# A change to a kernel

A Trainium2 kernel in raw Bass. Each change is traced through the code before it is run; then its result is given, and at the end why.

## The inputs

The reference program's inputs, by name, type and shape:

~~~text
L0_attn_x: float32 [4, 2048, 256]
L0_attn_w_q: float32 [256, 256]
L0_attn_w_k: float32 [256, 256]
L0_attn_w_v: float32 [256, 256]
L0_attn_w_o: float32 [256, 256]
L0_attn_b_o: float32 [256]
L0_ffn_gate_w: float32 [8, 256]
L0_ffn_gate_b: float32 [8]
L0_ffn_w1: float32 [8, 512, 256]
L0_ffn_b1: float32 [8, 512]
L0_ffn_w3: float32 [8, 512, 256]
L0_ffn_b3: float32 [8, 512]
L0_ffn_w2: float32 [8, 256, 256]
L0_ffn_b2: float32 [8, 256]
L0_ffn_sw1: float32 [512, 256]
L0_ffn_sb1: float32 [512]
L0_ffn_sw3: float32 [512, 256]
L0_ffn_sb3: float32 [512]
L0_ffn_sw2: float32 [256, 256]
L0_ffn_sb2: float32 [256]
~~~

## The kernel

This version passes the check below. Parts that the changes do not touch are left out, as marked.

~~~python
from contextlib import ExitStack
import numpy as np
import concourse.bass as bass
from concourse import mybir
P = 128
B, SEQ, D = 4, 2048, 256
T = B * SEQ
H, HD = 16, 16
PREFIX = (224 // 16) ** 2
E, F = 8, 256
KT = D // P
CH = 512
TPC = CH // P
NCH = T // CH
BCH = SEQ // CH
NT = T // P
TEAM = 4
TEAMS = H // TEAM
EPS = 1e-5
ALPHA, LIMIT = 1.702, 7.0
Q_SLOTS = (0, 0, 1)
K_SLOTS = (0, 1, 0)
SROWS = len(Q_SLOTS) * HD
GUARD = 2
KROWS = SROWS + GUARD
STRIP = 64
MASKED = -1.0e38
VA_W = 32
STRIP_W = 32
GREATEST = 3.0e38
ROUTED = 2 * T // CH + E - 1
# ... lines 32 to 34 left out
RW = D + LINE
# ... lines 36 to 52 left out
class Phase:
    def __init__(self, nc, ctx, name):
        self.nc, self.ctx, self.name = nc, ctx, name
        self.sems = []
        ctx.callback(self.end)
    def end(self):
        if self.sems:
            self.nc.clear_and_free_semaphores(self.sems)
            self.nc.all_engine_barrier()
    def sb(self, name, shape, dt=F32):
        return self.ctx.enter_context(self.nc.sbuf_tensor(f"{self.name}_{name}", shape, dt))
    def sb2(self, name, shape, dt=F32):
        return [self.sb(f"{name}{s}", shape, dt) for s in range(2)]
    def ps(self, name, shape):
        return self.ctx.enter_context(self.nc.psum_tensor(f"{self.name}_{name}", shape, F32))
    def sem(self, name):
        self.sems.append(self.nc.alloc_semaphore(f"{self.name}_{name}"))
        return self.sems[-1]
    def sem2(self, name):
        return [self.sem(f"{name}{s}") for s in range(2)]
# ... lines 73 to 99 left out
def bcast(ap, at, shape):
    return ap.unsqueeze(at).broadcast_to(shape)
def chunks_in(ap, count):
    return ap[:, 0:count * TPC * D].rearrange("p (c j d) -> p c j d", c=count, j=TPC)
def build(nc, x, w_attn, w_gate, b_o, gate_b, w_experts, out):
    def dram(name, shape, dt=F32):
        return nc.dram_tensor(name, shape, dt, kind="Internal").ap()
    qk_parts = dram("qk_parts", (NCH, 2, 2, D, CH))
    v_scr = dram("v_scr", (NCH, TEAMS, P, TPC * TEAM * HD))
    guard = dram("guard", (B, TEAMS, TEAM, GUARD, SEQ))
# ... lines 110 to 112 left out
    sums = dram("sums", (T + CH, D))
    rows_in = dram("rows_in", (ROUTED * CH, RW))
    x_ch = x.rearrange("b (c j p) d -> (b c) p j d", j=TPC, p=P)
    out_ch = out.rearrange("b (c p j) d -> (b c) p j d", j=TPC, p=P)
    ctx_ch = ctx_scr.rearrange("(c j p) d -> c p j d", j=TPC, p=P)
# ... lines 118 to 122 left out
    with ExitStack() as whole:
        keep = Phase(nc, whole, "keep")
        ident = keep.sb("ident", [P, P])
        power = keep.sb("power", [P, TPC])
        minus_one = keep.sb("minus_one", [P, TPC])
        heads_of = keep.sb("heads_of", [P, STRIP_W], BF16)
        norms = keep.sb("norms", [P, NCH])
        gw = keep.sb("gw", [P, KT, E])
        tails = keep.sb("tails", [P, NT, TAIL])
        own = keep.sb("own", [P, ROUTED, E])
# ... lines 133 to 136 left out
        x_loaded = [keep.sem(f"rows{b}_loaded") for b in range(RING)]
        w_loaded = keep.sem2("weights_loaded")
        with ExitStack() as first_half:
# ... lines 140 to 147 stand in the diff
                out_bias = out_first.sb("bias", [P, D])
                out_loaded = out_first.sem("loaded")
# ... lines 150 to 156 stand in the diff
                    def load_first(sp):
                        sp.dma_start(first_rows[:, :, 0:D], tok_ch[0]).then_inc(x_loaded[0], 16)
                        sp.dma_start(first_weights[:], w_experts[E]).then_inc(w_loaded[0], 16)
# ... lines 160 to 219 stand in the diff
    dve.wait_ge(stats_done[s], (n + 1) * TPC)
    dve.sem_inc(stats_seen, 1)
    for j in range(TPC):
        nc.vector.bn_aggr(mv[:, j], stats[:, j]).then_inc(mv_done[s], 1)
def inverse_roots(nc, pool, power, s, mv, std, rstd, mv_done, mv_seen, std_done, rstd_done, k):
# ... lines 225 to 228 left out
    nc.gpsimd.tensor_tensor(rstd[s][:], std[s][:], power[:], ALU.pow).then_inc(rstd_done[s], 1)
def offsets(nc, pool, minus_one, s, mv, negated, rstd, shift, negated_done, rstd_done, shift_done, k):
    nc.gpsimd.tensor_tensor(negated[s][:], mv[s][:, :, 0], minus_one[:], ALU.mult).then_inc(negated_done[s], 1)
# ... lines 232 to 234 left out
def transposes(nc, psum, src, ident):
    for k in range(KT):
        for j in range(TPC):
            last = nc.tensor.transpose(psum[:, k, j * P:(j + 1) * P], src[:, j, k * P:(k + 1) * P], ident[:])
    return last
PARTS3 = ((0, 0), (0, 1), (1, 0))
def product(nc, psum, left, right, lsl, rsl):
    steps = [(k, a, b) for k in range(KT) for a, b in PARTS3]
    for i, (k, a, b) in enumerate(steps):
# ... lines 244 to 253 stand in the diff
        std = ph.sb2("std", [P, TPC])
        rstd = ph.sb2("rstd", [P, TPC])
# ... lines 256 to 264 stand in the diff
        stats_done, mv_done = ph.sem2("stats_done"), ph.sem2("mv_done")
        stats_seen, mv_seen = ph.sem("stats_seen"), ph.sem("mv_seen")
        std_done, rstd_done = ph.sem2("std_done"), ph.sem2("rstd_done")
        negated_done, shift_done = ph.sem2("negated_done"), ph.sem2("shift_done")
        turned, xt_done, lo_done = ph.sem2("x_turned"), ph.sem2("xt_hi_done"), ph.sem2("xt_lo_done")
        q_done, v_done = ph.sem2("qk_product_done"), ph.sem2("v_product_done")
# ... lines 271 to 277 stand in the diff
            @block.sync
            def _(sp):
                def load(n, s):
# ... lines 281 to 292 stand in the diff
                        sp.wait_ge(q_lo[s], n * 2 + side + 1)
                        for part in range(2):
                            sp.dma_start(
                                qk_parts[chunk_of(n, s), side, part].rearrange("a (h r) t -> r (a h) t", r=P),
                                qk[s][:, part, 2 * side:2 * side + 2, :].bitcast(F32)).then_inc(qk_stored[s], 16)
                    sp.wait_ge(v_copied[s], n + 1)
                    sp.dma_start(v_scr[chunk_of(n, s)].rearrange("a q p w -> p (a q) w"),
# ... lines 300 to 314 stand in the diff
                    pe.wait_ge(x_normed[s], n * TPC + TPC)
                    if s == 1:
                        pe.wait_ge(lo_done[0], n + 1)
                        pe.wait_ge(bounded[1], n)
                    else:
                        pe.wait_ge(lo_done[1], n)
                        pe.wait_ge(bounded[0], n)
                    transposes(nc, psT, xn[s], ident).then_inc(turned[s], 1)
                def norm_sums(n, s):
                    pe.wait_ge(squared[s], n * 2 + 2)
                    for m in range(4):
                        strip = slice(m * STRIP_W, (m + 1) * STRIP_W)
                        last = nc.tensor.matmul(psT[strip, 0, :], heads_of[:], square[:, m], start=True, stop=True,
                                                skip_group_check=True)
# ... lines 329 to 335 stand in the diff
                            norm_sums(*prv)
                        if s == 1:
                            pe.wait_ge(squared[0], n * 2 + side + 1)
                        else:
                            pe.wait_ge(squared[1], n * 2)
                        for m in range(2):
                            at = (2 * side + m) * P
                            last = product(nc, psP[side][:, m * CH:(m + 1) * CH], wqkv, xt[s],
                                           slice(at, at + P), slice(0, CH))
                        last.then_inc(q_done[s], 1)
                    if nxt is not None:
                        turn(*nxt)
# ... lines 348 to 355 left out
                    if nxt is None:
                        norm_sums(n, s)
                in_pairs(pe, NCH, step)
            @block.scalar
            def _(act):
                def hi(n, s):
                    act.wait_ge(turned[s], n + 1)
                    nc.scalar.activation(xt[s][0][:], psT[:], ACT.Copy).then_inc(xt_done[s], 1)
                def normalize(n, s):
                    act.wait_ge(shift_done[s], n + 1)
                    act.wait_ge(turned[s], n)
# ... lines 367 to 376 stand in the diff
                    prod = [psP[side][:].rearrange("p (m t) -> p m t", m=2) for side in range(2)]
                    for side in range(2):
                        act.wait_ge(q_done[s], n * 2 + side + 1)
                        nc.scalar.activation(qk[s][:, 0, 2 * side:2 * side + 2], prod[side], ACT.Copy)\
                            .then_inc(q_hi[s], 1)
                    if nxt is not None:
                        hi(*nxt)
                    if prv is not None:
                        act.wait_ge(summed[prv[1]], prv[0] + 1)
                    for side in range(2):
                        act.wait_ge(q_lo[s], n * 2 + side + 1)
                        nc.scalar.activation(square[:, 2 * side:2 * side + 2], prod[side], ACT.Square)\
                            .then_inc(squared[s], 1)
                in_pairs(act, NCH, step)
            @block.vector
            def _(dve):
                V = nc.vector
                def measure(n, s):
                    dve.wait_ge(x_loaded[s], n * 16 + 16)
                    dve.wait_ge(shift_done[s], n)
                    stats_of(nc, dve, xin[s], stats[s], mv[s], n, s, stats_done, stats_seen, mv_done)
                def lo(n, s):
                    dve.wait_ge(xt_done[s], n + 1)
                    V.tensor_tensor(xt[s][1][:], psT[:], xt[s][0][:].bitcast(F32), ALU.subtract)\
                        .then_inc(lo_done[s], 1)
                def bound(n, s):
# ... lines 403 to 413 stand in the diff
                        dve.wait_ge(q_hi[s], n * 2 + side + 1)
                        V.tensor_tensor(qk[s][:, 1, 2 * side:2 * side + 2],
                                        psP[side][:].rearrange("p (m t) -> p m t", m=2),
                                        qk[s][:, 0, 2 * side:2 * side + 2].bitcast(F32), ALU.subtract)\
                            .then_inc(q_lo[s], 1)
                    if nxt is not None:
                        lo(*nxt)
                    if after(n):
                        measure(n + 1, s)
                    dve.wait_ge(v_stored[s], n * 16)
                    dve.wait_ge(v_done[s], n + 1)
                    V.tensor_copy(va[s][:], psP[2][:].rearrange("p (j q w) -> p q j w", j=TPC, q=TEAMS)).then_inc(v_copied[s], 1)
                    if nxt is None:
# ... lines 427 to 433 stand in the diff
        row = ph.sb("row", [1, P])
        bounds = ph.sb("bounds", [1, P // 2])
        bound = ph.sb("bound", [1, 1])
        flagf = ph.sb("flagf", [1, 1])
        flag = ph.sb("flag", [1, 1], I32)
        qs = ph.sb("qs", [SROWS, SEQ], F32R)
        ks = ph.sb("ks", [SROWS, SEQ], F32R)
# ... lines 441 to 443 left out
        top = ph.sb("top", [P, SEQ // P])
        minus = ph.sb("minus", [P, SEQ // P])
# ... lines 446 to 448 left out
        zeroed, made = ph.sem("masks_zeroed"), ph.sem("masks_made")
        step, row_turned = ph.sem("bound_steps"), ph.sem("row_turned")
        loaded, scored, tops, negated = (ph.sem(n) for n in ("head_loaded", "scores_ready", "maxima", "negated"))
        minus_turned, cut, stored = (ph.sem(n) for n in ("maxima_turned", "parts_cut", "parts_stored"))
        HEADS = B * H
        QT = SEQ // P
        LOADS = 2 * len(Q_SLOTS)
        def all_heads(eng, head):
            needed = eng.value_load(flag[0:1, 0:1], min_val=0, max_val=1)
            with eng.If(needed > 0):
                with eng.Fori(0, B) as b:
                    with eng.Fori(0, TEAMS) as team:
                        for h in range(TEAM):
# ... lines 462 to 467 stand in the diff
                V = nc.vector
                V.tensor_reduce(greatest[:], norms[:], AX_X, ALU.max).then_inc(step, 1)
                dve.wait_ge(row_turned, 1)
                V.tensor_copy(row[:], pst[0:1, :]).then_inc(step, 1)
                dve.wait_ge(step, 2)
                V.tensor_tensor(bounds[:], row[:, 0:P // 2], row[:, P // 2:], ALU.mult).then_inc(step, 1)
                dve.wait_ge(step, 3)
                V.tensor_reduce(bound[:], bounds[:], AX_X, ALU.max).then_inc(step, 1)
                dve.wait_ge(step, 4)
                V.tensor_scalar(flagf[:], bound[:], SAFE * SAFE * HD, None, ALU.is_gt).then_inc(step, 1)
                dve.wait_ge(step, 5)
                V.tensor_copy(flag[:], flagf[:]).then_inc(step, 1)
            @block.tensor
            def _(pe):
                pe.wait_ge(step, 1)
# ... lines 483 to 495 stand in the diff
                pool.wait_ge(zeroed, 3)
                nc.gpsimd.affine_select(out=identb[:], in_=identb[:], compare_op=ALU.not_equal, fill=1.0,
                                        base=0, pattern=[[-1, P]], channel_multiplier=1).then_inc(made, 1)
                left = PREFIX - P
                nc.gpsimd.affine_select(out=tri[:], in_=tri[:], compare_op=ALU.is_ge, fill=MASKED,
                                        base=0, pattern=[[-1, P]], channel_multiplier=1).then_inc(made, 1)
                nc.gpsimd.affine_select(out=pre[:, left:], in_=pre[:, left:], compare_op=ALU.is_ge, fill=MASKED,
                                        base=-left, pattern=[[-1, P - left]], channel_multiplier=1)\
                    .then_inc(made, 1)
        with nc.Block() as block:
            @block.sync
            def _(sp):
                sp.sem_inc(stored, 1)
                def head(b, team, h, n):
                    sp.wait_ge(scored, n * QT + 1)
                    for side, buf, slots in ((0, qs, Q_SLOTS), (1, ks, K_SLOTS)):
                        for i, p in enumerate(slots):
                            sp.dma_start(
                                buf[i * HD:(i + 1) * HD].bitcast(F32).rearrange("r (c t) -> r c t", c=BCH),
                                qk_parts[bass.ds(b * BCH, BCH), side, p, bass.ds(team * TEAM * HD + h * HD, HD), :]
                                .rearrange("c r t -> r c t")).then_inc(loaded, 16)
                all_heads(sp, head)
            @block.tensor
            def _(pe):
                pe.sem_inc(scored, 1)
                def head(b, team, h, n):
                    pe.wait_ge(loaded, (n + 1) * 16 * LOADS)
                    for t in range(QT):
                        keys = max((t + 1) * P, PREFIX)
                        masked = (t + 1) * P > PREFIX
                        pe.wait_ge(tops, n * QT + t + 1)
                        for c in range(0, keys, CH):
                            end = min(c + CH, keys)
                            diagonal = masked and end == keys
                            last = nc.tensor.matmul(pss[:, c:end], qs[:, t * P:(t + 1) * P], ks[:, c:end],
                                                    start=True, stop=not diagonal)
                            if diagonal:
                                mask = pre if t * P < PREFIX else tri
                                last = nc.tensor.matmul(pss[:, keys - P:keys], identb[:], mask[:],
                                                        start=False, stop=True)
                        last.then_inc(scored, 1)
                    pe.wait_ge(negated, n + 1)
                    nc.tensor.transpose(pst[0:QT, :], minus[:], ident[:]).then_inc(minus_turned, 1)
                all_heads(pe, head)
            @block.vector
            def _(dve):
                V = nc.vector
                dve.sem_inc(tops, 1)
                def head(b, team, h, n):
                    for t in range(QT):
                        keys = max((t + 1) * P, PREFIX)
                        dve.wait_ge(scored, n * QT + t + 2)
                        V.tensor_reduce(top[:, t:t + 1], pss[:, 0:keys], AX_X, ALU.max).then_inc(tops, 1)
                    dve.wait_ge(tops, n * QT + QT + 1)
                    V.tensor_scalar(minus[:], top[:], -1.0, None, ALU.mult).then_inc(negated, 1)
                    dve.wait_ge(minus_turned, n + 1)
                    dve.wait_ge(stored, n * 16 * GUARD + 1)
                    V.tensor_copy(part[:, 0], pst[0:QT, :]).then_inc(cut, 1)
                    dve.wait_ge(cut, n * GUARD + 1)
                    V.tensor_tensor(part[:, 1], pst[0:QT, :], part[:, 0].bitcast(F32), ALU.subtract).then_inc(cut, 1)
                all_heads(dve, head)
            @block.scalar
            def _(act):
                def head(b, team, h, n):
                    act.wait_ge(cut, n * GUARD + GUARD)
                    for g in range(GUARD):
                        act.dma_start(guard[bass.ds(b, 1), bass.ds(team, 1), h, g].rearrange(
                            "a q (t p) -> t (a q p)", p=P), part[:, g].bitcast(F32)).then_inc(stored, 16)
                all_heads(act, head)
# ... lines 565 to 579 left out
HALVES = TEAM // 2
PLACE = 24
SBUFS = 3
PBUFS = 4
# ... lines 584 to 600 left out
for u in RING_UNITS:
    HALF_ORDER += [(u, half) for half in range(HALVES)]
# ... lines 603 to 607 left out
USED_AT = {u: at + 1 for at, u in enumerate(VALUE_ORDER)}
HALF_AT = {uh: e for e, uh in enumerate(HALF_ORDER)}
EXPED_AT = {uh: at + 1 for at, uh in enumerate(uh for uh in HALF_ORDER if not late(uh[0]))}
VECTOR_AT = {uh: at for at, uh in enumerate(uh for uh in HALF_ORDER if late(uh[0]))}
LOG2E = 1.4426950408889634
LOWEST = -126.0
# ... lines 614 to 622 stand in the diff
        ones = ph.sb("ones", [GUARD, CH])
        ones_made, ones_set = ph.sem("ones_made"), ph.sem("ones_set")
        first = [ph.sem(f"first_team_loaded{c}") for c in range(BCH)]
        loaded = ph.sem2("heads_loaded")
        FIRST_LOADS = 2 * 2 * len(Q_SLOTS) + 1
        LOADS = 2 * TEAM * len(Q_SLOTS) + 1 + 2
        def load_parts(eng, team, cols, done, side):
            s, b, at = team % 2, team // TEAMS, team % TEAMS * TEAM * HD
            chunks = slice(b * BCH + cols.start, b * BCH + cols.stop)
            width = slice(cols.start * CH, cols.stop * CH)
            for i, part in enumerate((Q_SLOTS, K_SLOTS)[side]):
                rows = qk_parts[chunks, side, part, at:at + TEAM * HD, :].rearrange(
                    "c (g h r) t -> h r g c t", g=HALVES, h=2)
                for h in range(2):
                    to = (qs, ks)[side][s][h * STRIP + i * HD:h * STRIP + (i + 1) * HD, :, width].bitcast(F32)
                    if cols.stop - cols.start == 1:
                        eng.dma_start(to, rows[h, :, :, 0]).then_inc(done, 16)
                    else:
                        for g in range(HALVES):
                            eng.dma_start(to[:, g].rearrange("r (c t) -> r c t", t=CH), rows[h, :, g])\
                                .then_inc(done, 16)
        def load_values(eng, team, cols, done):
            chunks = slice(team // TEAMS * BCH + cols.start, team // TEAMS * BCH + cols.stop)
            eng.dma_start(vin[team % 2][:, cols.start * TPC:cols.stop * TPC].rearrange("p (c j) w -> p c (j w)", j=TPC),
                          v_scr[chunks, team % TEAMS].rearrange("c p w -> p c w")).then_inc(done, 16)
        def load_heads(eng, team, cols, done):
# ... lines 649 to 675 stand in the diff
        tri = ph.sb("tri", [P, P])
        pre = ph.sb("pre", [P, 2 * P])
        ZR = 12
# ... lines 679 to 682 left out
        zeros = ph.sb("zeros", [P, ZR, RW])
# ... lines 684 to 687 left out
        made, filled = ph.sem("masks_made"), ph.sem("masks_filled")
        cleared, placed = ph.sem("values_cleared"), ph.sem("values_placed")
        scored, exped, masked, used = (ph.sem(n) for n in ("scores_ready", "probs_ready", "probs_masked", "probs_used"))
        late_read, late_step, late_done = ph.sem("late_scores_read"), ph.sem2("late_steps"), ph.sem("late_probs_ready")
        o_copied, o_turned = ph.sem("out_copied"), ph.sem("out_turned")
        inverted, c_done = ph.sem("denominators_inverted"), ph.sem("context_done")
        stored = ph.sem2("context_stored")
# ... lines 695 to 712 left out
        def wait_probs_free(eng, u):
            if u in RING_OF:
                if RING_OF[u] >= PBUFS:
                    eng.wait_ge(used, USED_AT[RING_UNITS[RING_OF[u] - PBUFS]])
            elif late(u - NU):
                eng.wait_ge(used, USED_AT[u - NU])
        def wait_probs_ready(eng, u):
            for half in range(HALVES):
                if (u, half) in EXPED_AT:
                    eng.wait_ge(exped, EXPED_AT[u, half])
                else:
                    eng.wait_ge(late_done, VECTOR_AT[u, half] + 1)
        def wait_scores_read(eng, e):
            if e >= 0:
                if HALF_ORDER[e] in EXPED_AT:
# ... lines 728 to 739 stand in the diff
        with nc.Block() as block:
            @block.gpsimd
            def _(pool):
# ... lines 743 to 746 left out
                nc.gpsimd.affine_select(out=pre[:, 0:P + left], in_=pre[:, 0:P + left], compare_op=ALU.is_gt, fill=0.0,
                                        base=left, pattern=[[0, P + left]], channel_multiplier=-1).then_inc(made, 1)
                nc.gpsimd.affine_select(out=pre[:, P + left:], in_=pre[:, P + left:], compare_op=ALU.is_ge,
                                        fill=0.0, base=left, pattern=[[1, P - left]],
                                        channel_multiplier=-1).then_inc(made, 1)
                nc.gpsimd.affine_select(out=tri[:], in_=tri[:], compare_op=ALU.is_ge, fill=0.0,
                                        base=0, pattern=[[1, P]], channel_multiplier=-1).then_inc(made, 1)
                nc.gpsimd.memset(zeros[:], 0.0).then_inc(z_made, 1)
                nc.gpsimd.iota(spare[:], pattern=[[1, ZR]], base=0, channel_multiplier=ZR).then_inc(z_made, 1)
# ... lines 756 to 761 left out
                for s in range(2):
                    pool.wait_ge(stored[s], ALL_TEAMS * BCH // 2 * 16)
            @block.sync
            def _(sp):
# ... lines 766 to 783 left out
                sp.wait_ge(stored[0], ((TEAMS - 1) * BCH // 2 + 1) * 16)
# ... lines 785 to 788 left out
            def _(pe):
                pe.wait_ge(ones_set, 4 * 16)
                def scores(u, halves):
# ... lines 792 to 794 left out
                    if i == 0:
                        pe.wait_ge(loaded[s], loads_by(team) * 16)
                    if team == 0 and blocks[0][0] == 0:
                        pe.wait_ge(first[c], FIRST_LOADS * 16)
                    for half in halves:
                        e = HALF_AT[u, half]
                        wait_scores_read(pe, e - SBUFS)
                        for kt, q0, at in blocks:
                            for h in range(2):
                                rows = slice(h * STRIP, h * STRIP + KROWS)
# ... lines 805 to 809 left out
                def values(u):
# ... lines 811 to 816 left out
                    if blocks[0][0] == 0:
                        pe.wait_ge(placed, c + 1 if team == 0 else BCH + team)
# ... lines 819 to 832 left out
                for r in range(len(RING_UNITS) + TURN):
                    if r < len(RING_UNITS):
                        u = RING_UNITS[r]
                        scores(u, range(HALVES))
# ... lines 837 to 840 left out
                    if 0 <= r - VALUES < len(RING_UNITS):
                        u = RING_UNITS[r - VALUES]
                        values(u)
                        if late_of(u) and u % NU == LATE_USED:
# ... lines 845 to 851 stand in the diff
                    for half in range(HALVES):
                        e = HALF_AT[u, half]
                        act.wait_ge(scored, e + 1)
                        nc.scalar.activation(probs_of(u)[:, half * 2:half * 2 + 2, start:],
                                             pss[e % SBUFS][:, :, start:], ACT.Exp, scale=HD ** -0.5)\
                            .then_inc(exped, 1)
            @block.vector
            def _(dve):
                V = nc.vector
                def place(team, cols):
# ... lines 862 to 864 left out
                    else:
                        dve.wait_ge(loaded[s], loads_by(team) * 16)
                        wait_from_one(dve, used, (team - 1) * NU)
                    tiles = slice(cols.start * TPC, cols.stop * TPC)
                    V.tensor_copy(va[s][:, tiles].rearrange("p t (h w) -> p (t h) w", w=VA_W)[:, :, 1:1 + HD],
                                  vin[s][:, tiles].rearrange("p t (h d) -> p (t h) d", d=HD)).then_inc(placed, 1)
                def clear(s):
                    V.memset(va[s][:], 0.0).then_inc(cleared, 1)
# ... lines 873 to 888 left out
                def power_of(u, half, side, stage):
                    f, p, to = frac[side], poly[side], probs_of(u)[:, half * 2:half * 2 + 2]
# ... lines 891 to 913 left out
                    else:
                        V.scalar_tensor_tensor(to, p[:], 1.0, to, ALU.add, ALU.mult).then_inc(late_done, 1)
# ... lines 916 to 929 left out
                dve.wait_ge(made, 3)
# ... lines 931 to 957 left out
def attention_out(nc, ident, power, minus_one, wo, gw, x_ch, ctx_ch, x1_scr, tok_ch, logits,
                  first_cin, bias, first_loaded):
    with ExitStack() as ctx:
        ph = Phase(nc, ctx, "out")
        cin = [first_cin, ph.sb("cin", [P, TPC, D])]
        xin = ph.sb2("xin", [P, TPC, D])
# ... lines 964 to 1022 left out
            def _(pool):
                def roots(i, c):
                    n, s = divmod(c, 2)
                    inverse_roots(nc, pool, power, s, mv[i], std[i], rstd[i], mv_done[i], mv_seen, std_done[i],
                                  rstd_done[i], n)
                    offsets(nc, pool, minus_one, s, mv[i], negated[i], rstd[i], shift[i], negated_done[i],
                            rstd_done[i], shift_done[i], n)
                for k in range(STEPS):
                    if chunk(k - ADD):
                        roots(1, k - ADD)
                    if chunk(k - PROJECT):
                        roots(0, k - PROJECT)
# ... lines 1035 to 1149 left out
def route(nc, ident, gate_b, logits, tails, own, slot, expert_of, load_first):
    with ExitStack() as ctx:
        ph = Phase(nc, ctx, "route")
# ... lines 1153 to 1166 left out
        before = ph.sb("before", [P, P])
        ones = ph.sb("ones", [P, NT])
# ... lines 1169 to 1177 left out
        base = ph.sb("base", [P, E])
# ... lines 1179 to 1184 left out
        made, zeroed, loaded = ph.sem("made"), ph.sem("zeroed"), ph.sem("loaded")
        step, exped, counted = ph.sem("vector_steps"), ph.sem("exp_done"), ph.sem("counted")
        shift = CH.bit_length() - 1
        with nc.Block() as block:
            @block.sync
            def _(sp):
                sp.dma_start(gb[:], bcast(gate_b, 0, [P, E])).then_inc(loaded, 16)
                load_first(sp)
            @block.gpsimd
            def _(pool):
                nc.gpsimd.memset(ones[:], 1.0).then_inc(made, 1)
                nc.gpsimd.memset(onesq[:], 1.0).then_inc(zeroed, 1)
                nc.gpsimd.iota(lane[:], pattern=[[1, E]], base=0, channel_multiplier=0,
                               allow_small_or_imprecise_dtypes=True).then_inc(made, 1)
                nc.gpsimd.iota(chunk0[:], pattern=[[CH, ROUTED]], base=0, channel_multiplier=0,
                               allow_small_or_imprecise_dtypes=True).then_inc(made, 1)
                nc.gpsimd.memset(past[:, :, 0:1], 1.0).then_inc(made, 1)
                nc.gpsimd.iota(tails[:, :, 0].rearrange("p (c j) -> p c j", j=TPC),
                               pattern=[[CH, NCH], [1, TPC]], base=0, channel_multiplier=TPC,
                               allow_small_or_imprecise_dtypes=True).then_inc(made, 1)
                pool.wait_ge(zeroed, 1)
                nc.gpsimd.affine_select(out=before[:], in_=onesq[:], compare_op=ALU.is_gt, fill=0.0,
                                        base=0, pattern=[[1, P]], channel_multiplier=-1).then_inc(made, 1)
            @block.scalar
            def _(act):
                act.wait_ge(step, 2)
                nc.scalar.activation(ex[:], ex[:], ACT.Exp).then_inc(exped, 1)
            @block.tensor
            def _(pe):
                pe.wait_ge(made, 6)
                pe.wait_ge(step, BOTH_STEP)
                nc.tensor.matmul(psp[:].rearrange("p t e -> p (t e)"), before[:],
                                 both[:].rearrange("p t e -> p (t e)"), start=True, stop=True).then_inc(counted, 1)
                nc.tensor.matmul(pst[:].rearrange("p t e -> p (t e)"), onesq[:],
                                 both[:].rearrange("p t e -> p (t e)"), start=True, stop=True).then_inc(counted, 1)
# ... lines 1220 to 1278 left out
        ph = Phase(nc, ctx, "moe")
        wraw = [first_raw, ph.sb("wraw", [P, WROW])]
        w = [[ph.sb(f"w{s}_{h}", [P, WM], F32R) for h in ("hi", "lo")] for s in range(2)]
        ring = [first_rows] + [ph.sb(f"rows{b}", [P, TPC, RW]) for b in range(1, RING)]
# ... lines 1283 to 1298 left out
        whole = {p: ph.sb(f"acc{p}", [P, 2, TPC, D])[:] for p in range(3)}
        whole.update({4 + i: chunks_in(wraw[i][:], 2) for i in range(2)})
        whole[6] = chunks_in(u[:].rearrange("p f t -> p (f t)"), 2)
# ... lines 1302 to 1319 left out
        w_hi, w_lo, w_bias = (ph.sem2(n) for n in ("weights_hi", "weights_lo", "biases_copied"))
# ... lines 1321 to 1783 left out
~~~

## The check

Each version is built for the chip and then run in the instruction-level simulator with its race detector on. The run must end, and the outputs must be finite and agree with the reference within bounds. A version can fail by a data race, a semaphore race, a deadlock, NaN or inf, wrong values, a read of memory that it has not written, or a refusal by the build. The simulator fills memory that was never written with NaN and refuses most reads of bytes that still belong to an earlier tile. The race detector takes semaphore waits and drains, with what follows from them, as order. Queue order serves between TensorE's matmuls and transposes, except in the row-tile case below; on another engine it does not order a compute instruction's write after an earlier compute instruction's read, whatever the distance. It also counts as data races, when nothing orders them, two engines on one PSUM bank and 32-partition quadrant, reads included; two matmuls from different row tiles of one tiling mode into one bank and quadrant; and two Pool instructions in which different Q7 cores both read or both write the same 16 partitions, the cores being counted from each operand's start partition. A wait on an engine's compute instruction covers its earlier compute instructions. Most reads of SBUF or PSUM bytes last written under another tensor's name are refused, padding included.

## Change 1, to the kernel above

~~~diff
--- before.py
+++ after.py
@@ -140,8 +140,9 @@
             weights = Phase(nc, first_half, "weights")
             wo = [weights.sb(f"wo_{h}", [P, KT, D], F32R) for h in ("hi", "lo")]
             wqkv = [weights.sb(f"wqkv_{h}", [P, KT, 3 * D], F32R) for h in ("hi", "lo")]
-            prepare(nc, ident, power, minus_one, heads_of, wqkv, wo, gw, w_attn, w_gate, guard)
-            project(nc, ident, power, minus_one, heads_of, norms, wqkv, x_ch, qk_parts, v_scr)
+            qk_stored, v_stored = weights.sem2("qk_stored"), weights.sem2("v_stored")
+            project(nc, ident, power, minus_one, heads_of, norms, wqkv, wo, gw, w_attn, w_gate, guard, x_ch,
+                    qk_parts, v_scr, qk_stored, v_stored)
             with ExitStack() as between:
                 out_first = Phase(nc, between, "out_first")
                 out_cin = out_first.sb("cin", [P, TPC, D])
@@ -150,7 +151,7 @@
                 def load_out_first(sp):
                     sp.dma_start(out_bias[:], bcast(b_o, 0, [P, D])).then_inc(out_loaded, 16)
                     sp.dma_start(out_cin[:], ctx_run[0]).then_inc(out_loaded, 16)
-                attend(nc, ident, norms, qk_parts, v_scr, guard, ctx_ch, rows_in, sums, load_out_first)
+                attend(nc, ident, norms, qk_parts, v_scr, guard, qk_stored, v_stored, ctx_ch, rows_in, sums, load_out_first)
                 with nc.psum_tensor("logits", [P, NT, E], F32) as logits:
                     attention_out(nc, ident, power, minus_one, wo, gw, x_run, ctx_run, x1_scr, tok_ch, logits,
                                   out_cin, out_bias, out_loaded)
@@ -160,60 +161,6 @@
                     route(nc, ident, gate_b, logits, tails, own, slot, expert_of, load_first)
         experts(nc, ident, tok_ch, rows_in, rin_ch, sum_ch, sums, w_experts, tails, own, slot, expert_of, x1_scr, out_ch,
                 first_rows, first_weights, x_loaded, w_loaded)
-def prepare(nc, ident, power, minus_one, heads_of, wqkv, wo, gw, w_attn, w_gate, guard):
-    with ExitStack() as ctx:
-        ph = Phase(nc, ctx, "prep")
-        raw = ph.sb("raw", [P, 4, KT, D])
-        zeros = ph.sb("zeros", [P, SEQ // 2])
-        made = ph.sem("constants_made")
-        iz = ph.sem("identity_zeroed")
-        loaded = [ph.sem(f"weight{m}_loaded") for m in range(5)]
-        hi_done = ph.sem("hi_done")
-        lo_done = ph.sem("lo_done")
-        zeroed = ph.sem("scratch_zeroed")
-        parts = [(raw[:, m], [wqkv[h][:, :, m * D:(m + 1) * D] for h in range(2)]) for m in range(3)]
-        parts += [(raw[:, 3], [wo[h][:] for h in range(2)])]
-        with nc.Block() as block:
-            @block.gpsimd
-            def _(pool):
-                nc.gpsimd.memset(ident[:], 0.0).then_inc(iz, 1)
-                nc.gpsimd.memset(power[:], -0.5).then_inc(made, 1)
-                nc.gpsimd.memset(minus_one[:], -1.0).then_inc(made, 1)
-                nc.gpsimd.memset(zeros[:], 0.0).then_inc(made, 1)
-                nc.gpsimd.memset(heads_of[:], 0.0).then_inc(iz, 1)
-                pool.wait_ge(iz, 2)
-                nc.gpsimd.affine_select(out=ident[:], in_=ident[:], compare_op=ALU.not_equal, fill=1.0,
-                                        base=0, pattern=[[-1, P]], channel_multiplier=1).then_inc(made, 1)
-                own = heads_of[:, 0:P // HD]
-                nc.gpsimd.memset(own, 1.0).then_inc(iz, 1)
-                pool.wait_ge(iz, 3)
-                nc.gpsimd.affine_select(out=own, in_=own, compare_op=ALU.is_ge, fill=0.0, base=0,
-                                        pattern=[[-HD, P // HD]], channel_multiplier=1).then_inc(iz, 1)
-                pool.wait_ge(iz, 4)
-                nc.gpsimd.affine_select(out=own, in_=own, compare_op=ALU.is_ge, fill=0.0, base=HD - 1,
-                                        pattern=[[HD, P // HD]], channel_multiplier=-1).then_inc(iz, 1)
-                pool.wait_ge(iz, 5)
-                pool.wait_ge(made, 4)
-                rows = B * H
-                pool.dma_start(guard.rearrange("b q h g (i t) -> (b q h) (g i) t", i=2),
-                               bcast(zeros[0:rows, :], 1, [rows, 2 * GUARD, SEQ // 2])).then_inc(zeroed, 16)
-                pool.wait_ge(zeroed, 16)
-            @block.sync
-            def _(sp):
-                for m in range(4):
-                    sp.dma_start(raw[:, m], w_attn[m]).then_inc(loaded[m], 16)
-                sp.dma_start(gw[:], w_gate).then_inc(loaded[4], 16)
-                sp.wait_ge(loaded[4], 16)
-            @block.scalar
-            def _(act):
-                for m, (whole, cut) in enumerate(parts):
-                    act.wait_ge(loaded[m], 16)
-                    nc.scalar.activation(cut[0], whole, ACT.Copy).then_inc(hi_done, 1)
-            @block.vector
-            def _(dve):
-                for m, (whole, cut) in enumerate(parts):
-                    dve.wait_ge(hi_done, m + 1)
-                    nc.vector.tensor_tensor(cut[1], whole, cut[0].bitcast(F32), ALU.subtract).then_inc(lo_done, 1)
 def stats_of(nc, dve, src, stats, mv, n, s, stats_done, stats_seen, mv_done):
     for j in range(TPC):
         nc.vector.bn_stats(stats[:, j], src[:, j]).then_inc(stats_done[s], 1)
@@ -244,10 +191,18 @@
         last = nc.tensor.matmul(psum, left[a][:, k, lsl], right[b][:, k, rsl],
                                 start=(i == 0), stop=(i == len(steps) - 1))
     return last
-def project(nc, ident, power, minus_one, heads_of, norms, wqkv, x_ch, qk_parts, v_scr):
+def project(nc, ident, power, minus_one, heads_of, norms, wqkv, wo, gw, w_attn, w_gate, guard, x_ch, qk_parts, v_scr,
+            qk_stored, v_stored):
     with ExitStack() as ctx:
         ph = Phase(nc, ctx, "proj")
-        xin = ph.sb2("xin", [P, TPC, D])
+        made = ph.sem("constants_made")
+        iz = ph.sem("identity_zeroed")
+        loaded = [ph.sem(f"weight{m}_loaded") for m in range(5)]
+        cut_hi, cut_lo = ph.sem("weights_hi"), ph.sem("weights_lo")
+        zeroed = ph.sem("scratch_zeroed")
+        qk = ph.sb2("qk", [P, 2, 4, CH], F32R)
+        square = ph.sb("square", [P, 4, CH], BF16)
+        va = ph.sb2("va", [P, TEAMS, TPC, TEAM * HD])
         xn = ph.sb2("xn", [P, TPC, D])
         stats = ph.sb2("stats", [P, TPC, 6])
         mv = ph.sb2("mv", [P, TPC, 2])
@@ -256,9 +211,11 @@
         negated = ph.sb2("negated", [P, TPC])
         shift = ph.sb2("shift", [P, TPC])
         xt = [[ph.sb(f"xt{s}_{h}", [P, KT, CH], F32R) for h in ("hi", "lo")] for s in range(2)]
-        qk = ph.sb2("qk", [P, 2, 4, CH], F32R)
-        square = ph.sb("square", [P, 4, CH], BF16)
-        va = ph.sb2("va", [P, TEAMS, TPC, TEAM * HD])
+        xin = ph.sb2("xin", [P, TPC, D])
+        raw = ph.sb("raw", [P, 4, KT, D])
+        zeros = ph.sb("zeros", [P, SEQ // 2])
+        parts = [(raw[:, m], [wqkv[h][:, :, m * D:(m + 1) * D] for h in range(2)]) for m in range(3)]
+        parts += [(raw[:, 3], [wo[h][:] for h in range(2)])]
         psT = ph.ps("psT", [P, KT, CH])
         psP = [ph.ps(f"psP{i}", [P, 2 * CH]) for i in range(3)]
         x_loaded, x_normed = ph.sem2("x_loaded"), ph.sem2("x_normed")
@@ -271,7 +228,6 @@
         q_hi, q_lo = ph.sem2("qk_hi"), ph.sem2("qk_lo")
         v_copied = ph.sem2("v_copied")
         squared, summed, bounded = ph.sem2("squared"), ph.sem2("norms_summed"), ph.sem2("norms_bounded")
-        qk_stored, v_stored = ph.sem2("qk_stored"), ph.sem2("v_stored")
         def after(n):
             return not (isinstance(n, int) and n == NCH // 2 - 1)
         with nc.Block() as block:
@@ -281,12 +237,18 @@
                     sp.wait_ge(x_normed[s], n * TPC)
                     sp.dma_start(xin[s][:], x_ch[chunk_of(n, s)].rearrange("a p j d -> p (a j) d"))\
                         .then_inc(x_loaded[s], 16)
+                def load_weights(which):
+                    for m in which:
+                        sp.dma_start(raw[:, m], w_attn[m]).then_inc(loaded[m], 16)
                 def step(at):
                     n, s = at(0)
                     if not at(-1):
                         load(0, 0)
+                        load_weights(range(3))
                         load(0, 1)
                         load(1, 0)
+                        load_weights(range(3, 4))
+                        sp.dma_start(gw[:], w_gate).then_inc(loaded[4], 16)
                     if at(3):
                         load(*at(3))
                     for side in range(2):
@@ -300,15 +262,37 @@
                                  va[s][:].rearrange("p q j w -> p q (j w)"))\
                         .then_inc(v_stored[s], 16)
                 in_steps(sp, NCH, step)
-                for s in range(2):
-                    sp.wait_ge(qk_stored[s], NCH // 2 * 64)
-                    sp.wait_ge(v_stored[s], NCH // 2 * 16)
+                sp.wait_ge(loaded[4], 16)
             @block.gpsimd
             def _(pool):
+                nc.gpsimd.memset(ident[:], 0.0).then_inc(iz, 1)
+                nc.gpsimd.memset(power[:], -0.5).then_inc(made, 1)
+                nc.gpsimd.memset(minus_one[:], -1.0).then_inc(made, 1)
+                nc.gpsimd.memset(zeros[:], 0.0).then_inc(made, 1)
+                nc.gpsimd.memset(heads_of[:], 0.0).then_inc(iz, 1)
+                pool.wait_ge(iz, 2)
+                nc.gpsimd.affine_select(out=ident[:], in_=ident[:], compare_op=ALU.not_equal, fill=1.0,
+                                        base=0, pattern=[[-1, P]], channel_multiplier=1).then_inc(made, 1)
+                own = heads_of[:, 0:P // HD]
+                nc.gpsimd.memset(own, 1.0).then_inc(iz, 1)
+                pool.wait_ge(iz, 3)
+                nc.gpsimd.affine_select(out=own, in_=own, compare_op=ALU.is_ge, fill=0.0, base=0,
+                                        pattern=[[-HD, P // HD]], channel_multiplier=1).then_inc(iz, 1)
+                pool.wait_ge(iz, 4)
+                nc.gpsimd.affine_select(out=own, in_=own, compare_op=ALU.is_ge, fill=0.0, base=HD - 1,
+                                        pattern=[[HD, P // HD]], channel_multiplier=-1).then_inc(iz, 1)
+                pool.wait_ge(made, 4)
+                def zero_guard():
+                    rows = B * H
+                    pool.dma_start(guard.rearrange("b q h g (i t) -> (b q h) (g i) t", i=2),
+                                   bcast(zeros[0:rows, :], 1, [rows, 2 * GUARD, SEQ // 2])).then_inc(zeroed, 16)
                 def step(n, s, nxt, prv):
                     inverse_roots(nc, pool, power, s, mv, std, rstd, mv_done, mv_seen, std_done, rstd_done, n)
                     offsets(nc, pool, minus_one, s, mv, negated, rstd, shift, negated_done, rstd_done, shift_done, n)
+                    if nxt is None:
+                        zero_guard()
                 in_pairs(pool, NCH, step)
+                pool.wait_ge(zeroed, 16)
             @block.tensor
             def _(pe):
                 def turn(n, s):
@@ -329,7 +313,10 @@
                     last.then_inc(summed[s], 1)
                 def step(n, s, nxt, prv):
                     if prv is None:
+                        pe.wait_ge(made, 4)
+                        pe.wait_ge(iz, 5)
                         turn(0, 0)
+                        pe.wait_ge(cut_lo, 3)
                     pe.wait_ge(lo_done[s], n + 1)
                     for side in range(2):
                         if side == 1 and prv is not None:
@@ -367,10 +354,17 @@
                     for j in range(TPC):
                         nc.scalar.activation(xn[s][:, j], xin[s][:, j], ACT.Identity, bias=shift[s][:, j:j + 1],
                                              scale=rstd[s][:, j:j + 1]).then_inc(x_normed[s], 1)
+                def cut_weights(which):
+                    for m in which:
+                        whole, cut = parts[m]
+                        act.wait_ge(loaded[m], 16)
+                        nc.scalar.activation(cut[0], whole, ACT.Copy).then_inc(cut_hi, 1)
                 def step(n, s, nxt, prv):
                     if prv is None:
+                        cut_weights(range(3))
                         normalize(0, 0)
                         hi(0, 0)
+                        cut_weights(range(3, 4))
                     if nxt is not None:
                         normalize(*nxt)
                     act.wait_ge(qk_stored[s], n * 64)
@@ -403,11 +397,18 @@
                     dve.wait_ge(summed[s], n + 1)
                     V.tensor_reduce(norms[:, bass.ds(n * 2 + s, 1)], psT[:, 0, :], AX_X, ALU.max)\
                         .then_inc(bounded[s], 1)
+                def cut_weights(which):
+                    for m in which:
+                        whole, cut = parts[m]
+                        dve.wait_ge(cut_hi, m + 1)
+                        V.tensor_tensor(cut[1], whole, cut[0].bitcast(F32), ALU.subtract).then_inc(cut_lo, 1)
                 def step(n, s, nxt, prv):
                     if prv is None:
                         measure(0, 0)
+                        cut_weights(range(3))
                         lo(0, 0)
                         measure(0, 1)
+                        cut_weights(range(3, 4))
                     if prv is not None:
                         bound(*prv)
                     for side in range(2):
@@ -427,7 +428,8 @@
                         bound(n, s)
                 in_pairs(dve, NCH, step)
 SAFE = 40.0
-def find_maxima(nc, ident, norms, qk_parts, guard, load_queries, load_keys, fill_ones):
+def find_maxima(nc, ident, norms, qk_parts, guard, qk_stored, v_stored, load_queries, load_keys, load_ones,
+                load_first_guard):
     with ExitStack() as ctx:
         ph = Phase(nc, ctx, "max")
         greatest = ph.sb("greatest", [P, 1])
@@ -462,6 +464,8 @@
                             head(b, team, h, b * H + team * TEAM + h)
                 if eng is nc.scalar:
                     eng.wait_ge(stored, HEADS * 16 * GUARD + 1)
+            if eng is nc.scalar:
+                load_first_guard(eng)
         with nc.Block() as block:
             @block.vector
             def _(dve):
@@ -483,13 +487,19 @@
                 nc.tensor.transpose(pst[0:1, :], greatest[:], ident[:]).then_inc(row_turned, 1)
             @block.sync
             def _(sp):
+                sp.wait_ge(qk_stored[0], 64)
+                sp.wait_ge(v_stored[0], 16)
                 load_queries(sp)
+                for s in range(2):
+                    sp.wait_ge(qk_stored[s], NCH // 2 * 64)
+                    sp.wait_ge(v_stored[s], NCH // 2 * 16)
             @block.scalar
             def _(act):
+                act.wait_ge(qk_stored[0], 64)
                 load_keys(act)
             @block.gpsimd
             def _(pool):
-                fill_ones(pool)
+                load_ones(pool)
                 nc.gpsimd.memset(identb[:], 0.0).then_inc(zeroed, 1)
                 nc.gpsimd.memset(tri[:], 0.0).then_inc(zeroed, 1)
                 nc.gpsimd.memset(pre[:], 0.0).then_inc(zeroed, 1)
@@ -614,9 +624,13 @@
 ROUND = 1.5 * 2.0 ** 23 + 127.0
 POWERS = (-0.6931469775972935, 0.2402224208411893, -0.055507337459397184, 0.009671512697276688, -0.001326472638887228)
 POLY = 10
-def attend(nc, ident, norms, qk_parts, v_scr, guard, ctx_ch, rows_in, sums, load_out_first):
+def attend(nc, ident, norms, qk_parts, v_scr, guard, qk_stored, v_stored, ctx_ch, rows_in, sums, load_out_first):
     with ExitStack() as ctx:
         ph = Phase(nc, ctx, "att")
+        va = ph.sb2("va", [P, SEQ // P, TEAM * VA_W])
+        prob = [ph.sb(f"prob{i}", [P, TEAM, CH]) for i in range(PBUFS)]
+        frac = ph.sb2("frac", [P, 2, CH])
+        poly = ph.sb2("poly", [P, 2, CH])
         qs = ph.sb2("qs", [P, HALVES, SEQ], F32R)
         ks = ph.sb2("ks", [P, HALVES, SEQ], F32R)
         vin = ph.sb2("vin", [P, SEQ // P, TEAM * HD])
@@ -649,27 +663,30 @@
             load_parts(eng, team, cols, done, 0)
             load_parts(eng, team, cols, done, 1)
             load_values(eng, team, cols, done)
-        def load_ones(sp):
-            sp.wait_ge(ones_made, 1)
+        def load_ones(pool):
+            nc.gpsimd.memset(ones[:], 1.0).then_inc(ones_made, 1)
+            pool.wait_ge(ones_made, 1)
             for s in range(2):
                 for h in range(2):
                     to = h * STRIP + SROWS
-                    sp.dma_start(ks[s][to:to + GUARD].bitcast(F32).rearrange("r g (c t) -> r (g c) t", t=CH),
-                                 bcast(ones[:], 1, [GUARD, HALVES * BCH, CH])).then_inc(ones_set, 16)
+                    pool.dma_start(ks[s][to:to + GUARD].bitcast(F32).rearrange("r g (c t) -> r (g c) t", t=CH),
+                                   bcast(ones[:], 1, [GUARD, HALVES * BCH, CH])).then_inc(ones_set, 16)
         def load_queries(sp):
             load_parts(sp, 0, slice(0, 1), first[0], 0)
             load_values(sp, 0, slice(0, 1), first[0])
-            load_ones(sp)
         def load_keys(act):
             load_parts(act, 0, slice(0, 1), first[0], 1)
-        def fill_ones(pool):
-            nc.gpsimd.memset(ones[:], 1.0).then_inc(ones_made, 1)
-        find_maxima(nc, ident, norms, qk_parts, guard, load_queries, load_keys, fill_ones)
-        va = ph.sb2("va", [P, SEQ // P, TEAM * VA_W])
-        prob = [ph.sb(f"prob{i}", [P, TEAM, CH]) for i in range(PBUFS)]
+        def load_guard(eng, team):
+            s, b = team % 2, team // TEAMS
+            rows = guard[b, team % TEAMS].rearrange("(g h) r t -> h r g t", g=HALVES)
+            for h in range(2):
+                to = h * STRIP + SROWS
+                eng.dma_start(qs[s][to:to + GUARD].bitcast(F32), rows[h]).then_inc(loaded[s], 16)
+        def load_first_guard(act):
+            load_guard(act, 0)
+        find_maxima(nc, ident, norms, qk_parts, guard, qk_stored, v_stored, load_queries, load_keys, load_ones,
+                    load_first_guard)
         late_prob = ph.sb("late_prob", [P, TEAM, CH])
-        frac = ph.sb2("frac", [P, 2, CH])
-        poly = ph.sb2("poly", [P, 2, CH])
         osb = ph.sb2("osb", [P, CH])
         rden = ph.sb2("rden", [P, TPC * TEAM])
         cout = ph.sb2("cout", [P, TPC, TEAM * HD])
@@ -728,12 +745,6 @@
                     eng.wait_ge(exped, EXPED_AT[HALF_ORDER[e]])
                 else:
                     eng.wait_ge(late_read, VECTOR_AT[HALF_ORDER[e]] + 1)
-        def load_guard(eng, team):
-            s, b = team % 2, team // TEAMS
-            rows = guard[b, team % TEAMS].rearrange("(g h) r t -> h r g t", g=HALVES)
-            for h in range(2):
-                to = h * STRIP + SROWS
-                eng.dma_start(qs[s][to:to + GUARD].bitcast(F32), rows[h]).then_inc(loaded[s], 16)
         def wait_from_one(eng, sem, n):
             if n > 0:
                 eng.wait_ge(sem, n)
@@ -845,7 +856,6 @@
                             values(late_of(u))
             @block.scalar
             def _(act):
-                load_guard(act, 0)
                 for u in RING_UNITS:
                     wait_probs_free(act, u)
                     start = UNITS[u % NU][2]
~~~

### Trace

1. The diff, hunk by hunk.
   - `build`: `prepare` is gone. `qk_stored` and `v_stored` are made in the `weights` phase and passed to `project` and `attend`.
   - `prepare` deleted: `raw`, `zeros`, five load semaphores, the constants, the weight cuts and the guard zeroing.
   - `project`: allocation reordered (`qk`, `square`, `va` first; `xin`, `raw`, `zeros` last). Weight loads go on sync, constants on Pool, cuts on ACT and DVE. `zero_guard` runs in Pool's last step. PE gains waits on `made`, `iz`, `cut_lo`. Sync's final store waits go.
   - `find_maxima`: sync and ACT wait on `qk_stored[0]`/`v_stored[0]`, sync later waits for all stores, Pool calls `load_ones`, ACT calls `load_first_guard` after the If.
   - `attend`: `va`, `prob`, `frac`, `poly` are allocated before `qs`. `load_ones` moves to Pool's queue, and `load_guard` is defined earlier. ACT's `load_guard(act, 0)` leaves the main block.

2. Constants. `made` counts `power` 1, `minus_one` 2, `zeros` 3, `ident` select 4. `iz` counts `ident` 1, `heads_of` 2, `own` memset 3, selects 4 and 5. Does any reader escape? Pool does `pool.wait_ge(made, 4)` before `inverse_roots` reads `power`. PE does `pe.wait_ge(made, 4)` and `pe.wait_ge(iz, 5)` before `turn(0, 0)` reads `ident` and, later, `norm_sums` reads `heads_of`. Pool lost `wait_ge(iz, 5)`, but Pool never reads `heads_of` again. Each dependent select has its own wait (2, 3, 4), which the Trainium skill's GPSIMD page asks for between Pool instructions that depend across cores. Closed.

3. Weight cuts. ACT waits `loaded[m]`, writes `cut[0]` and increments `cut_hi`; DVE waits `cut_hi` m+1, writes `cut[1]` and increments `cut_lo`. PE's first `product` comes after `pe.wait_ge(cut_lo, 3)`. That covers q, k and v columns 0 to 767 in both parts, because DVE's third cut is ordered after ACT's third. Part 3 is `wo`, read only in `attention_out`, beyond the block's closing barrier. `gw` is covered by `sp.wait_ge(loaded[4], 16)`. Operand shapes are those of the deleted block: `[P, KT, D]`, SBUF, all 128 partitions.

4. Could the start-up cycle lock?
   - Sync: `load(0,0)`, weights 0 to 2, `load(0,1)`, then `load(1,0)` waiting `x_normed[0]` >= 4, then weight 3.
   - ACT: cuts 0 to 2 (all issued already), `normalize(0,0)`, which raises `x_normed[0]` to 4, `hi(0,0)`, then cut 3.
   - DVE: `measure(0,0)`, low cuts 0 to 2, `lo(0,0)`, `measure(0,1)`, low cut 3.
   - PE: `turn(0,0)` after `x_normed[0]` = 4, then `cut_lo` 3.

   ACT's cut 3 needs `loaded[3]`, issued after `x_normed[0]` = 4, which ACT already gave. DVE's low cut 3 needs ACT's cut 3, which needs only `turned[0]` = 1 from PE through `hi(0,0)`. ACT's `normalize(0,1)` needs `measure(0,1)`, which DVE puts before low cut 3. No cycle.

5. Guard zeroing. `zeros` is written under `made` 3 and read by a Pool DMA issued after `made` 4. `if nxt is None: zero_guard()` relies on `in_pairs`, whose text is left out; PE and DVE use the same argument for their last `norm_sums` and `bound`, so it marks one last step. `pool.wait_ge(zeroed, 16)` closes the DMA before the block ends, so neither reuse of `zeros` nor a reader of `guard` can precede it.

6. Stores still in flight after `project`. The last trips read `qk` and `va` by DMA with no wait before the phase frees them. Who may write those bytes? In bytes per partition from the end of `weights`: `qk` 2 x 16384 = 32768, `square` 4096, `va` 2 x 4096 = 8192, so the risk lies in 0 to 45056. With the nested contexts placed one after another, the next tenants are `out_first` `cin` 4096 and `bias` 1024, then `va` 16384, `prob` 32768, `frac` 8192, `poly` 8192, ending at 70656. `qs` therefore starts at 70656, past 45056, and `find_maxima` allocates after that.
   Does anything in its first block write `cin`, `bias`, `va`, `prob`, `frac` or `poly`? The printed lines touch only small tiles, masks, `qs`, `ks`, `vin` and `ones`. Sync then waits `qk_stored[s]` >= 8 x 64 = 512 and `v_stored[s]` >= 128 before that block closes. Every later writer, `clear` and the exponentials included, comes after it.

7. Bytes at 70656 and above held the tail of `xt`, `xin`, `raw` or `zeros`. Their readers are engine instructions ended by the block barrier, or the guard DMA that Pool waited for. Loads into `xin` were each awaited by `measure`. Closed.

8. Early reads of chunk 0. Sync waits `qk_stored[0]` >= 64 and `v_stored[0]` >= 16. The Trainium skill's DMA page warns that increments of several DMAs on one semaphore can fill a count. Can store (1, 0) help reach 64? ACT does `act.wait_ge(qk_stored[s], n * 64)` before rewriting `qk[0]` at n = 1, and store (1, 0) waits for `q_lo`, which follows that. So the first 64 come from the four stores of (0, 0) alone. DVE's `v_stored[s]` wait at `n * 16` does the same for values. Stores still in flight belong to the last trips and other chunks of `qk_parts`, so the DRAM regions are disjoint. In the second block, `head` reads any chunk, after the full waits.

9. Semaphore lifetime. `qk_stored` and `v_stored` belong to `weights`, so `proj`'s clear leaves them out. They are cleared after `route`, long after 512 and 128 were awaited.

10. `load_ones` on Pool. The memset raises `ones_made` to 1, Pool waits, then four DMAs write `ks` rows 48 to 49 and 112 to 113. `load_parts` writes rows 0 to 47 and 64 to 111: no overlap. `pe.wait_ge(ones_set, 4 * 16)` takes exactly 64. No cast: `bitcast(F32)` from F32. Legal on the software queue.

11. `load_first_guard`. It is called when `eng is nc.scalar`, the test already used for the `stored` wait. With the flag at 0, `guard` holds the zeros from step 5; with 1, ACT first waits `HEADS * 16 * GUARD + 1`, all its own writes. Destination `qs[0]` rows 48 to 49 and 112 to 113 in `attend` is live and distinct from `find_maxima`'s `qs`. `loaded[0]` is `attend`'s by closure, so 32 arrives as before and is not cleared by the `max` phase. It is one call in place of one, so counts stand. The name `loaded` inside `find_maxima` is another variable and does not interfere.

12. Space. During `find_maxima` the four moved groups add 65536. The `max` tiles, two of 8192 plus small ones, stand where `late_prob` 8192, `osb` 4096, `cout` 2048 and `zeros` (12 rows of `RW`, over 12 KiB) later stand in the same phase. On the printed sizes that later, unchanged total is the larger one. `project` grows to about 90 KiB above `weights`. No refusal follows.

13. Weighing: no fault was found. The riskiest access is the reuse of `qk`/`va` bytes while the last stores read them. It is closed by `sp.wait_ge(qk_stored[s], NCH // 2 * 64)` and `sp.wait_ge(v_stored[s], NCH // 2 * 16)` in `find_maxima`'s first block, together with the early placement of `va` and `prob`. The remaining doubt lies in the unprinted helpers. Forecast: it passes.

Verdict before the run: it passes the check (chance of passing: 84 in 100).

### Result

The version passed the check. It also gave the right result on a Trainium2 chip.

## Why change 1 passed

A near version failed with a data race:

~~~text
RaceCondition: Single-core race (core 0)
WRITE(att_ks0) without proper synchronization with prior op READ(proj_qk0) that updates weights_qk_stored0 to 464, but this WRITE only waited on weights_qk_stored0 >= 448. Both are SDMA packets (numbered per (queue, engine) ring, over the whole run, in the order their producers registered them): prior is packets on HWDGE queue of SP (qSPDynamicHW) engines 0,1,2,3,4,5,6,7,8,9,10,11,12,13,14,15 (#91 on engine 0); current is packets on HWDGE queue of Activation (qActDynamicHW) engines 0,1,2,3,4,5,6,7,8,9,10,11,12,13,14,15 (#0 on engine 0): different DMA queues, and nothing but a waited semaphore  [cut]
[cut]
~~~

From that version to this one:

~~~diff
--- before.py
+++ after.py
@@ -196,6 +196,4 @@
     with ExitStack() as ctx:
         ph = Phase(nc, ctx, "proj")
-        raw = ph.sb("raw", [P, 4, KT, D])
-        zeros = ph.sb("zeros", [P, SEQ // 2])
         made = ph.sem("constants_made")
         iz = ph.sem("identity_zeroed")
@@ -203,7 +201,7 @@
         cut_hi, cut_lo = ph.sem("weights_hi"), ph.sem("weights_lo")
         zeroed = ph.sem("scratch_zeroed")
-        parts = [(raw[:, m], [wqkv[h][:, :, m * D:(m + 1) * D] for h in range(2)]) for m in range(3)]
-        parts += [(raw[:, 3], [wo[h][:] for h in range(2)])]
-        xin = ph.sb2("xin", [P, TPC, D])
+        qk = ph.sb2("qk", [P, 2, 4, CH], F32R)
+        square = ph.sb("square", [P, 4, CH], BF16)
+        va = ph.sb2("va", [P, TEAMS, TPC, TEAM * HD])
         xn = ph.sb2("xn", [P, TPC, D])
         stats = ph.sb2("stats", [P, TPC, 6])
@@ -214,7 +212,9 @@
         shift = ph.sb2("shift", [P, TPC])
         xt = [[ph.sb(f"xt{s}_{h}", [P, KT, CH], F32R) for h in ("hi", "lo")] for s in range(2)]
-        qk = ph.sb2("qk", [P, 2, 4, CH], F32R)
-        square = ph.sb("square", [P, 4, CH], BF16)
-        va = ph.sb2("va", [P, TEAMS, TPC, TEAM * HD])
+        xin = ph.sb2("xin", [P, TPC, D])
+        raw = ph.sb("raw", [P, 4, KT, D])
+        zeros = ph.sb("zeros", [P, SEQ // 2])
+        parts = [(raw[:, m], [wqkv[h][:, :, m * D:(m + 1) * D] for h in range(2)]) for m in range(3)]
+        parts += [(raw[:, 3], [wo[h][:] for h in range(2)])]
         psT = ph.ps("psT", [P, KT, CH])
         psP = [ph.ps(f"psP{i}", [P, 2 * CH]) for i in range(3)]
@@ -628,4 +628,8 @@
     with ExitStack() as ctx:
         ph = Phase(nc, ctx, "att")
+        va = ph.sb2("va", [P, SEQ // P, TEAM * VA_W])
+        prob = [ph.sb(f"prob{i}", [P, TEAM, CH]) for i in range(PBUFS)]
+        frac = ph.sb2("frac", [P, 2, CH])
+        poly = ph.sb2("poly", [P, 2, CH])
         qs = ph.sb2("qs", [P, HALVES, SEQ], F32R)
         ks = ph.sb2("ks", [P, HALVES, SEQ], F32R)
@@ -683,9 +687,5 @@
         find_maxima(nc, ident, norms, qk_parts, guard, qk_stored, v_stored, load_queries, load_keys, load_ones,
                     load_first_guard)
-        va = ph.sb2("va", [P, SEQ // P, TEAM * VA_W])
-        prob = [ph.sb(f"prob{i}", [P, TEAM, CH]) for i in range(PBUFS)]
         late_prob = ph.sb("late_prob", [P, TEAM, CH])
-        frac = ph.sb2("frac", [P, 2, CH])
-        poly = ph.sb2("poly", [P, 2, CH])
         osb = ph.sb2("osb", [P, CH])
         rden = ph.sb2("rden", [P, TPC * TEAM])
~~~

After change 1, `project` ends while its last stores may still be reading `qk` and `va`, because the waits for all stores now stand in `find_maxima`. The easiest break is the first loads of `attend`: the waits put before them, such as `act.wait_ge(qk_stored[0], 64)`, ask only for the first trip's stores, and ACT's highest earlier wait, 448, does not cover the last trip's.

What prevents it is placement. `qk`, `square` and `va` come first in `project`, 45056 bytes per partition. In `attend`, `va`, `prob`, `frac` and `poly` come before `qs`, 65536 bytes, after the 5120 of `out_first`. On nested placement `qs` starts at 70656. Nothing printed in the first block of `find_maxima` writes below that, and that block ends only after `sp.wait_ge(qk_stored[s], NCH // 2 * 64)`.

The near version had the waits but not the order. There `ks0` spans 37888 to 54272 and `qk0` starts near 45440, so they overlap. Its message names exactly WRITE(att_ks0) against READ(proj_qk0). The value 448 is 7 x 64, the last trip's `act.wait_ge(qk_stored[s], n * 64)`; 464 is one store of that trip.

The deciding rule, from the message and the DMA page: DMAs on different queues are ordered only by a waited semaphore. The offsets assume that the allocator places contexts one after another.

The trace in hindsight. The forecast was right. Step 6 decided it, and its sums recount: 45056 bytes of stored tensors, 70656 for the start of `qs`, final waits of 512 and 128.

Step 7 is false in "held the tail of `xt`": on the printed sizes `xt` ends near 70016, below 70656, so those bytes held `xin`, `raw` and `zeros`. Its closing is unaffected.

Step 5 rested on the left-out `in_pairs`, and step 6 on assumed contiguous placement. The near version's race pair fits that placement, and the pass settles the doubt about the unprinted helpers for this version; the chip run agreed.

To carry over. When a wait for DMA stores is moved past the end of the phase that owns their source buffers, compute which later tensors take those bytes and check that every write to them follows the full semaphore count, not only the count for the data being loaded.
